# A change to a kernel

A Trainium2 kernel in Tile. Each change is traced through the code before it is run; then its result is given, and at the end why.

## The inputs

From the reference program:

~~~python
kernel_name = 'mk_sandwich_d1_jaxref_r4_06d1b7'
~~~

The reference program's inputs, by name, type and shape:

~~~text
L0_attn_x: float32 [8, 512, 256]
L0_attn_in_proj_w: float32 [1024, 256]
L0_attn_conv_w: float32 [512, 1, 4]
L0_attn_conv_b: float32 [512]
L0_attn_x_proj_w: float32 [33, 512]
L0_attn_dt_proj_w: float32 [512, 1]
L0_attn_dt_proj_b: float32 [512]
L0_attn_A_log: float32 [512, 16]
L0_attn_D: float32 [512]
L0_attn_out_proj_w: float32 [256, 512]
L0_ffn_Wq: float32 [16, 256, 64]
L0_ffn_Wk: float32 [16, 256, 64]
L0_ffn_Wv: float32 [16, 8, 256, 64]
L0_ffn_Wo: float32 [16, 8, 64, 256]
L0_ffn_Wsel_v: float32 [16, 8, 256]
L0_ffn_Wsel_o: float32 [16, 8, 256]
L0_ffn_ln1_g: float32 [256]
L0_ffn_ln1_b: float32 [256]
L0_ffn_ln2_g: float32 [256]
L0_ffn_ln2_b: float32 [256]
L0_ffn_W1: float32 [256, 1024]
L0_ffn_b1: float32 [1024]
L0_ffn_W2: float32 [1024, 256]
L0_ffn_b2: float32 [256]
~~~

## The kernel

This version passes the check below. Parts that the changes do not touch are left out, as marked.

~~~python
import heapq
import math
from contextlib import ExitStack
import concourse.bass as bass
import concourse.tile as tile
from concourse import mybir
from concourse._compat import with_exitstack
from concourse.masks import make_identity
F32 = mybir.dt.float32
AF = mybir.ActivationFunctionType
ALU = mybir.AluOpType
AX = mybir.AxisListType
PSUM = bass.MemoryType.PSUM
P = 128
B, S, D = 8, 512, 256
ND = D // P
NT = S // P
DI, NS, KC = 512, 16, 4
NC = DI // P
NG = 2
H, HP, E, F = 16, 64, 8, 1024
NF = F // P
NROT, BASE = 32, 10000.0
EPS = 1e-5
X0 = 6.5
S0 = 0.99849881774
FAR = 1e30
LEAST = 0.5
NET, FIRST = -9, 0.2
NS_PER_COL = {"tensor_tensor_scan": 2.2, "reciprocal": 6.4, "bn_stats": 1.5}
MANUAL = {mybir.EngineType.PE, mybir.EngineType.DVE, mybir.EngineType.Activation, mybir.EngineType.Pool}
CW, CB, DTB, DD, AL = 0, 4, 5, 6, 7
NCH = AL + NS
class _Norm:
    def __init__(self, nc, vector, const, pool):
        self.nc, self.vector, self.pool = nc, vector, pool
        self.power = const.tile([P, NT], F32, name="minus_half")
        nc.gpsimd.memset(self.power, -0.5)
    def __call__(self, out, rows):
        nc, vector, n = self.nc, self.vector, len(rows)
        st = self.pool.tile([P, n, 6], F32, tag="ln_st", name="ln_st")
        mv = self.pool.tile([P, n, 2], F32, tag="ln_mv", name="ln_mv")
        rs = self.pool.tile([P, n], F32, tag="ln_rs", name="ln_rs")
        for i, r in enumerate(rows):
            vector.bn_stats(st[:, i, :], r)
            vector.bn_aggr(mv[:, i, :], st[:, i, :])
            yield 0.0
        vector.tensor_scalar(rs, mv[:, :, 1], EPS, None, ALU.add)
        nc.gpsimd.tensor_tensor(rs, rs, self.power[:, :n], ALU.pow)
        yield 1.5
        for i, r in enumerate(rows):
            vector.tensor_scalar(
                out[:, i, :], r, mv[:, i, 0:1], rs[:, i : i + 1], ALU.subtract, ALU.mult
            )
            yield 0.1
class _Order:
    def __init__(self):
        self.now, self.n, self.queue, self.rest = 0.0, 0, [], []
        self.here, self.vec = 0.0, 0.0
    def pe(self, us):
        self.now += us
        self.here = self.now
    def vector(self, us):
        self.vec = max(self.vec, self.here) + us
    def after(self, us, do):
        heapq.heappush(self.queue, (self.here + us, self.n, do))
        self.n += 1
    def then(self, us, do):
        heapq.heappush(self.queue, (max(self.here, self.vec) + us, self.n, do))
        self.n += 1
    def start(self, parts, rank, us=0.0):
        self.rest.append([self.here + us, rank, parts])
    def _part(self, r, at):
        self.here, vec = at, self.vec
        wait = next(r[2], None)
        if wait is None:
            self.rest.remove(r)
        else:
            r[0] = max(self.here, self.vec if self.vec > vec else 0.0) + wait
    def run(self, until=None):
        while until is None or not until():
            due = self.queue[0][0] if self.queue else self.now + FAR
            most = min(due, self.now)
            ready = [r for r in self.rest if r[0] <= most]
            if ready and self.vec < most - LEAST + 1e-6:
                r = min(ready, key=lambda r: r[1])
                self._part(r, max(r[0], self.vec))
            elif due <= self.now:
                self.here = due
                heapq.heappop(self.queue)[2]()
            else:
                self.here = self.now
                if until is None:
                    return
                times = [max(r[0], self.vec + LEAST) for r in self.rest] + [due]
                self.now = self.here = min(times)
class _Vector:
    def __init__(self, engine, order):
        self.engine, self.order = engine, order
    def __getattr__(self, name):
        def traced(*args, **kw):
            cols = max(math.prod(a.shape[1:]) for a in args if hasattr(a, "shape"))
            self.order.vector(0.1 + NS_PER_COL.get(name, 1.13) * 1e-3 * cols)
            return getattr(self.engine, name)(*args, **kw)
        return traced
# ... lines 106 to 126 left out
):
    nc = tc.nc
    const = ctx.enter_context(tc.tile_pool(name="const", bufs=1))
    small = ctx.enter_context(tc.tile_pool(name="small", bufs=3))
    ident = const.tile([P, P], F32, name="ident")
    make_identity(nc, ident)
    order_of = _Order()
    vector = _Vector(nc.vector, order_of)
    norm = _Norm(nc, vector, const, small)
    args = (x, m_in, m_chan, m_x, m_dt, m_out, wqk, wv, wo, wsel, w1, b1, w2, rows, rope, turn)
    _layers(tc, ident, order_of, vector, norm, *args, out)
def _layers(
    tc, ident, order_of, vector, norm, x, m_in, m_chan, m_x, m_dt, m_out, wqk, wv, wo, wsel, w1,
    b1, w2, rows, rope, turn, out,
):
    nc = tc.nc
    with ExitStack() as ctx:
        pool = lambda name, bufs, **kw: ctx.enter_context(tc.tile_pool(name=name, bufs=bufs, **kw))
        const = pool("const1", 1)
        wpool = pool("weights", 2)
        seq = pool("seq", 2)
        big = pool("big", 7)
        half = pool("half", 5)
        work = pool("work", 2)
        one = pool("one", 1)
        step = pool("step", 2)
        small = pool("small1", 4)
        psum = pool("psum", 3, space=PSUM)
        psum_a = pool("psum_a", 1, space=PSUM)
        x1_d = [tc.dram_tile([P, NT, D], F32, name=f"x1_d_{b}") for b in range(B)]
        go_d = [tc.dram_tile([H * E, S], F32, name=f"go_d_{b}") for b in range(B)]
        bc_d = [tc.dram_tile([2 * NS + 1, S], F32, name=f"bc_d_{b}") for b in range(B)]
        sz_d = [tc.dram_tile([NC // 2, P, 2, S], F32, name=f"sz_d_{b}") for b in range(B)]
        wqk_d = [tc.dram_tile([P, 2, ND, P], F32, name=f"wqk_d_{i}") for i in range(H // 2)]
        chan = const.tile([P, NC, NCH], F32, name="chan")
        w_x = const.tile([P, NC, 2 * NS + 1], F32, name="w_x")
        w_dt = const.tile([P, NC], F32, name="w_dt")
        decay = const.tile([P, NC, NS], F32, name="decay")
        w_sel = const.tile([P, ND, 2 * H * E], F32, name="w_sel")
        angle = const.tile([P, 2, 1, S], F32, name="angle")
        sign = const.tile([P, 1], F32, name="sign")
        b1_t = const.tile([P, NF], F32, name="b1_t")
        rows_t = const.tile([P, 4, D], F32, name="rows_t")
        g1, o1, g2, o2 = (rows_t[:, i : i + 1, :].to_broadcast([P, NT, D]) for i in range(4))
        order = const.tile([P, E], F32, name="order")
        for e in range(E):
            nc.gpsimd.memset(order[:, e : e + 1], float(E - e))
        def first_constants():
            nc.sync.dma_start(out=chan, in_=m_chan)
            nc.sync.dma_start(out=w_x, in_=m_x)
            nc.sync.dma_start(out=w_dt, in_=m_dt.rearrange("o (m p) -> p (o m)", p=P))
            nc.scalar.activation(decay, chan[:, :, AL : AL + NS], AF.Exp)
            nc.scalar.mul(decay, decay, -1.0)
        def later_constants():
            nc.sync.dma_start(out=w_sel, in_=wsel)
            nc.sync.dma_start(out=angle[:, :, 0, :], in_=rope)
            half_turn = half.tile([P, P], F32, tag="half", name="half_turn")
            nc.sync.dma_start(out=half_turn, in_=turn)
            nc.sync.dma_start(out=b1_t, in_=b1)
            nc.sync.dma_start(
                out=rows_t.rearrange("p r d -> p (r d)"),
                in_=rows[:, : 4 * D].to_broadcast([P, 4 * D]),
            )
            yield 8.0
            vector.tensor_reduce(sign, half_turn, AX.X, ALU.add)
            vector.tensor_scalar(angle[:, 1, 0, :], angle[:, 1, 0, :], sign, None, ALU.mult)
            for i in range(H // 2):
                w = wpool.tile([P, 2, ND, P], F32, tag="wqk", name=f"wqk_s_{i}")
                nc.sync.dma_start(out=w, in_=wqk[i])
                yield 6.0
                nc.scalar.mul(w[:, 0], w[:, 0], HP**-0.5)
                nc.sync.dma_start(out=wqk_d[i], in_=w)
        def banks(name):
            return psum.tile([P, 2, S], F32, tag="mm", name=name)
        def to_features(to, frm, name):
            ps = banks(f"ps_tr_{name}")
            for c in range(ND):
                for t in range(NT):
                    nc.tensor.transpose(ps[:, c, bass.ts(t, P)], frm[:, t, bass.ts(c, P)], ident)
            nc.scalar.copy(to, ps)
        das = [const.tile([P, NG, S], F32, name=f"da_{i}") for i in range(2)]
        for da in das:
            nc.gpsimd.memset(da[:, :, 0:1], 0.0)
        n = NT * 2 * H
        state = {}
        pe, after, then = order_of.pe, order_of.after, order_of.then
        def front(b):
            while b > 1 and not (b - 2 in gated and (b < 3 or b - 3 in finished)):
                yield 1.0
            xin = big.tile([P, NT, D], F32, tag="big", name=f"xin_{b}")
            nc.sync.dma_start(out=xin, in_=x[b].rearrange("(t p) d -> p t d", p=P))
            xn = big.tile([P, NT, D], F32, tag="big", name=f"xn_m_{b}")
            yield 5.0
            yield from norm(xn, [xin[:, t, :] for t in range(NT)])
            xt = one.tile([P, ND, S], F32, tag="xt_m", name=f"xt_m_{b}")
# ... lines 222 to 224 left out
            def project(m):
                w = wpool.tile([P, ND, 2 * P], F32, tag="w_m", name=f"w_in_{b}_{m}")
                nc.sync.dma_start(out=w, in_=m_in[:, :, m * P : (m + 2) * P])
                ps = banks(f"ps_in_{b}_{m}")
                for i in range(2):
                    for c in range(ND):
                        nc.tensor.matmul(
                            ps[:, i, :], lhsT=w[:, c, bass.ts(i, P)], rhs=xt[:, c, :],
                            start=(c == 0), stop=(c == ND - 1),
                        )
                pe(3.42)
                return ps
            def gate():
                for m in range(0, NC, 2):
                    ps = project(NC + m)
                    sz = big.tile([P, 2, S], F32, tag="big", name=f"sz_{b}_{m}")
                    nc.scalar.activation(sz, ps, AF.Silu)
                    nc.sync.dma_start(out=sz_d[b][m // 2], in_=sz)
                    yield 1.5
            raw = []
            for m in range(0, NC, 2):
                ps = project(m)
                raw.append(big.tile([P, 2, S], F32, tag="big", name=f"raw_{b}_{m}"))
                nc.scalar.copy(raw[-1], ps)
                yield 1.2
            while b == 1 and 0 not in through:
                yield 1.0
            xs = []
            for m in range(NC):
                if m % 2 == 0:
                    xs.append(big.tile([P, 2, S], F32, tag="big", name=f"xs_{b}_{m}"))
                src, to = raw[m // 2][:, m % 2, :], xs[-1][:, m % 2, :]
                tap = lambda k: chan[:, m, CW + k : CW + k + 1]
                vector.tensor_scalar(
                    to, src, tap(KC - 1), chan[:, m, CB : CB + 1], ALU.mult, ALU.add
                )
                for k in range(KC - 1):
                    yield 0.0
                    late = KC - 1 - k
                    vector.scalar_tensor_tensor(
                        to[:, late:], src[:, : S - late], tap(k), to[:, late:], ALU.mult, ALU.add
                    )
                yield 0.0
# ... lines 268 to 270 left out
            yield 3.6
            px = banks(f"ps_x_{b}")
            for m in range(NC):
                nc.tensor.matmul(
                    px[: 2 * NS + 1, 0, :], lhsT=w_x[:, m, :], rhs=xs[m // 2][:, m % 2, :],
                    start=(m == 0), stop=(m == NC - 1),
                )
            pe(3.42)
            bcd = half.tile([2 * NS + 1, S], F32, tag="half", name=f"bcd_{b}")
            nc.scalar.copy(bcd, px[: 2 * NS + 1, 0, :])
            nc.sync.dma_start(out=bc_d[b], in_=bcd)
            row = half.tile([P, S], F32, tag="half", name=f"row_{b}")
            nc.sync.dma_start(
                out=row, in_=bc_d[b][2 * NS : 2 * NS + 1, :].to_broadcast([P, S])
            )
            yield 1.0
            if b:
                yield from gate()
            yield 2.0
            us, lns = [], []
            for m in range(0, NC, 2):
                u = big.tile([P, 2, S], F32, tag="big", name=f"u_{b}_{m}")
                for i in range(2):
                    nc.scalar.activation(u[:, i, :], row, AF.Abs, **step_size(m + i))
                yield 1.4
                nc.scalar.activation(u, u, AF.Exp, scale=-1.0)
                us.append(u)
                yield 1.1
            for u in us:
                m = 2 * len(lns)
                ln = big.tile([P, 2, S], F32, tag="big", name=f"ln_{b}_{m}")
                lns.append(ln)
                nc.scalar.activation(ln, u, AF.Ln, bias=1.0)
                yield 2.4
                for i in range(2):
                    w = half.tile([P, S], F32, tag="half", name=f"w_{b}_{m + i}")
                    vector.tensor_scalar(w, u[:, i, :], 1.0, 1.0, ALU.add, ALU.subtract)
                    yield 0.0
                    vector.tensor_tensor(u[:, i, :], u[:, i, :], w, ALU.subtract)
                    yield 0.0
                vector.tensor_tensor(ln, ln, u, ALU.add)
                yield 0.0
            prepared[b] = xs, lns, row
            if b == 0:
                yield 9.0
                yield from gate()
        def step_size(m):
            return dict(scale=w_dt[:, m : m + 1], bias=chan[:, m, DTB : DTB + 1])
        def mamba(b):
            while b not in prepared or (b and b - 1 not in scanned):
                yield 0.5
            xs, lns, row = prepared[b]
            dt = one.tile([P, NC, S], F32, tag="dt", name=f"dt_{b}")
            dtx = one.tile([P, NC, S], F32, tag="dtx", name=f"dtx_{b}")
            for m in range(NC):
                nc.scalar.activation(dt[:, m, :], row, AF.Relu, **step_size(m))
                if m % 2:
                    yield 1.0
            for m in range(0, NC, 2):
                two = slice(m, m + 2)
                vector.tensor_tensor(dt[:, two], dt[:, two], lns[m // 2], ALU.add)
                yield 0.0
                vector.tensor_tensor(dtx[:, two], dt[:, two], xs[m // 2], ALU.mult)
                yield 0.1
            while b and b - 1 not in through:
                yield 0.5
            xc = one.tile([P, NC, S], F32, tag="xc", name=f"xc_{b}")
            for m in range(NC):
                nc.scalar.mul(xc[:, m, :], xs[m // 2][:, m % 2, :], chan[:, m, DD : DD + 1])
            def decays(k):
                g, m = k // NC * NG, k % NC
                for j in range(NG):
                    nc.scalar.activation(
                        das[k % 2][:, j, 1:S], dt[:, m, 1:S], AF.Exp,
                        scale=decay[:, m, g + j : g + j + 1],
                    )
            def add(k, h, j):
                nc.gpsimd.dma_start(out=xc[:, k % NC, :], in_=h[:, j, :], accum_op=ALU.add)
            scanning.add(b)
            if b + 1 < B:
                order_of.start(front(b + 1), 2 * b - 1 if b else FIRST)
                order_of.start(mamba(b + 1), 2 * (b + 1))
            steps = NS // NG * NC
            decays(0)
            hs = {}
            for k in range(steps):
                g, m = k // NC * NG, k % NC
                if m == 0:
                    bt = step.tile([P, NG, S], F32, tag="bt", name=f"bt_{b}_{g}")
                    ct = step.tile([P, NG, S], F32, tag="ct", name=f"ct_{b}_{g}")
                    for to, r in ((bt, g), (ct, NS + g)):
                        nc.sync.dma_start(
                            out=to.rearrange("p n s -> p (n s)"),
                            in_=bc_d[b][r : r + NG, :].rearrange("n s -> (n s)").unsqueeze(0)
                            .to_broadcast([P, NG * S]),
                        )
                h = hs[k] = step.tile([P, NG, S], F32, tag="h", bufs=4, name=f"h_{b}_{k}")
                vector.tensor_tensor(
                    h, bt, dtx[:, m : m + 1, :].to_broadcast([P, NG, S]), ALU.mult
                )
                if k + 1 < steps:
                    decays(k + 1)
                yield 0.0
                flat = h.rearrange("p n s -> p (n s)")
                vector.tensor_tensor_scan(
                    flat, das[k % 2].rearrange("p n s -> p (n s)"), flat, 0.0, ALU.mult, ALU.add
                )
                if k:
# ... lines 379 to 381 left out
                yield 0.0
                vector.tensor_tensor(h, h, ct, ALU.mult)
                yield 0.0
            add(steps - 1, hs[steps - 1], 0)
            add(steps - 2, hs[steps - 2], 1)
            scanned.add(b)
            while 0 < b < B - 1 and b + 1 not in prepared:
                yield 0.5
            sz = []
            for m in range(0, NC, 2):
                sz.append(big.tile([P, 2, S], F32, tag="big", name=f"sz_1_{b}_{m}"))
                nc.sync.dma_start(out=sz[-1], in_=sz_d[b][m // 2])
            xin = big.tile([P, NT, D], F32, tag="big", name=f"xin_1_{b}")
            nc.sync.dma_start(out=xin, in_=x[b].rearrange("(t p) d -> p t d", p=P))
            yield 5.2
            add(steps - 1, hs[steps - 1], 1)
            yield 3.5
            for m in range(0, NC, 2):
                vector.tensor_tensor(xc[:, m : m + 2], xc[:, m : m + 2], sz[m // 2], ALU.mult)
                yield 0.0
            yield 0.1
            w = []
            for m in range(0, NC, 2):
                w.append(wpool.tile([P, 2, D], F32, tag="w_m", name=f"w_out_{b}_{m}"))
                nc.sync.dma_start(out=w[-1], in_=m_out[:, m : m + 2, :])
            po = banks(f"ps_out_{b}").rearrange("p a (t d) -> p (a t) d", d=D)
            for t in range(NT):
                for m in range(NC):
                    nc.tensor.matmul(
                        po[:, t, :], lhsT=xc[:, m, bass.ts(t, P)], rhs=w[m // 2][:, m % 2, :],
                        start=(m == 0), stop=(m == NC - 1),
                    )
                pe(1.71)
# ... lines 415 to 417 left out
            x1 = big.tile([P, NT, D], F32, tag="big", name=f"x1_{b}")
# ... lines 419 to 426 left out
            xn = big.tile([P, NT, D], F32, tag="big", name=f"xn_{b}")
            yield from norm(xn, [x1[:, t, :] for t in range(NT)])
            xt = seq.tile([P, ND, S], F32, tag="xt", name=f"xt_{b}")
# ... lines 430 to 432 left out
            key = big.tile([P, n, E], F32, tag="big", name=f"key_{b}")
            s = big.tile([P, n, E], F32, tag="big", name=f"s_{b}")
# ... lines 435 to 449 left out
            gv = seq.tile([P, NT, H, E], F32, tag="gv", name=f"gv_{b}")
            gt = half.tile([P, NT, H, E], F32, tag="half", name=f"gt_{b}")
            which = "p (t g h) e -> p t g h e"
            def best(g, to):
# ... lines 454 to 458 left out
                a = half.tile([P, NT, H, E], F32, tag="half", name=f"a_{b}_{g}")
# ... lines 460 to 463 left out
                for k in range(2):
                    hit = half.tile([P, NT, H, E], F32, tag="half", name=f"hit_{b}_{g}_{k}")
                    top = small.tile([P, NT, H], F32, tag="top", bufs=1, name=f"top_{b}_{g}_{k}")
# ... lines 467 to 492 left out
        def heads(b, best, gt):
# ... lines 494 to 501 left out
            go = half.tile([P, S], F32, tag="half", name=f"go_{b}")
# ... lines 503 to 505 left out
        class Pair:
            def __init__(self, b, pair):
                self.b, self.pair, self.id = b, pair, f"{b}_{pair}"
                self.xt, self.gv = state[b]
                self.p, self.og = {}, {}
                self.done = set()
            def need(self, *what):
                order_of.run(lambda: self.done.issuperset(what))
            def project(self):
                w = wpool.tile([P, 2, ND, P], F32, tag="wqk", name=f"wqk_{self.id}")
                nc.sync.dma_start(out=w, in_=wqk_d[self.pair])
                ps = banks(f"ps_qk_{self.id}")
                for i in range(2):
                    for c in range(ND):
                        nc.tensor.matmul(
                            ps[:, i, :], lhsT=w[:, i, c, :], rhs=self.xt[:, c, :],
                            start=(c == 0), stop=(c == ND - 1),
                        )
                pe(3.42)
                after(0.05, lambda: self.turned(ps))
            def turned(self, ps):
                self.sin = work.tile([P, 2, S], F32, tag="p", name=f"sin_{self.id}")
                vector.tensor_tensor(
                    self.sin, ps, angle[:, 1].to_broadcast([P, 2, S]), ALU.mult
                )
                self.qk = one.tile([P, 2, S], F32, tag="qk", name=f"qk_{self.id}")
                vector.tensor_tensor(
                    self.qk, ps, angle[:, 0].to_broadcast([P, 2, S]), ALU.mult
                )
                then(0.0, self.rotate)
            def rotate(self):
                for j in range(0, P, HP):
                    for to, frm in ((j, j + NROT // 2), (j + NROT // 2, j)):
                        nc.gpsimd.dma_start(
                            out=self.qk[to : to + NROT // 2].rearrange("p i s -> p (i s)"),
                            in_=self.sin[frm : frm + NROT // 2].rearrange("p i s -> p (i s)"),
                            accum_op=ALU.add,
                        )
                self.done.add("qk")
            def scores(self, t):
                self.need("qk")
                if t == 0:
                    self.pt = one.tile([P, 2, NT, S], F32, tag="pt", name=f"pt_{self.id}")
# ... lines 549 to 556 left out
                low = small.tile([P, 2], F32, tag="low", name=f"low_{self.id}_{t}")
                p = self.p[t] = work.tile([P, 2, S], F32, tag="p", name=f"p_{self.id}_{t}")
                total = small.tile([P, 2], F32, tag="total", name=f"total_{self.id}_{t}")
                def lowest():
                    vector.tensor_reduce(low, ps, AX.X, ALU.max, negate=True)
                    then(0.0, exponentials)
                def exponentials():
                    for j in range(2):
                        nc.scalar.activation(
                            p[:, j, :], ps[:, j, :], AF.Exp, bias=low[:, j : j + 1],
                            accum_out=total[:, j : j + 1],
                        )
                    after(2.0, scaled)
                def scaled():
                    vector.reciprocal(total, total)
                    for j in range(2):
                        nc.scalar.mul(p[:, j, :], p[:, j, :], total[:, j : j + 1])
                    self.done.add(("p", t))
# ... lines 575 to 584 left out
                def copied():
                    nc.scalar.copy(
                        self.pt[:, :, :, bass.ts(t, P)], pp.rearrange("p j (i q) -> p j i q", q=P)
                    )
                    self.done.add(("pt", t))
                after(0.05, copied)
            def values(self, k):
                if k == 0:
                    self.v = one.tile([P, 2, NT, HP], F32, tag="v", name=f"v_{self.id}")
                j, t = k // 2, k % 2 * 2
                if t == 0:
                    self.wv = wpool.tile([P, ND, E * HP], F32, tag="wv", name=f"wv_{self.id}_{j}")
# ... lines 597 to 606 left out
            def weighted(self, k, ps):
                j, t = k // 2, k % 2 * 2
                ve = work.tile([P, 2, E, HP], F32, tag="ve", name=f"ve_{self.id}_{k}")
# ... lines 610 to 620 left out
            def attend(self):
                self.need(*((of, t) for of in ("pt", "v") for t in range(NT)))
                po = banks(f"ps_o_{self.id}")
                for t in range(NT):
                    for j in range(2):
                        nc.tensor.matmul(
                            po[j * HP : j * HP + HP, 0, :], lhsT=self.v[:, j, t, :],
                            rhs=self.pt[:, j, t, :], start=(t == 0), stop=(t == NT - 1),
                        )
                pe(4.4)
                self.o = one.tile([P, 1, S], F32, tag="o", name=f"o_{self.id}")
                nc.scalar.copy(self.o, po[:, 0:1, :])
                after(0.8, lambda: self.weigh(0))
                after(0.9, lambda: self.weigh(1))
            def weigh(self, q):
                gb = wpool.tile([P, 2, S], F32, tag="gb", name=f"gb_{self.id}_{q}")
                for j in range(2):
                    r = (2 * self.pair + j) * E + 2 * q
                    nc.sync.dma_start(
                        out=gb[j * HP : j * HP + HP].rearrange("p e s -> p (e s)"),
                        in_=go_d[self.b][r : r + 2, :].rearrange("e s -> (e s)")
                        .unsqueeze(0).to_broadcast([HP, 2 * S]),
                    )
                og = self.og[q] = work.tile([P, 2, S], F32, tag="og", name=f"og_{self.id}_{q}")
                vector.tensor_tensor(og, self.o.to_broadcast([P, 2, S]), gb, ALU.mult)
            def add_output(self, k):
                if self.pair == 0 and k == 0:
                    sums[self.b] = psum_a.tile([P, ND, S], F32, tag="sum", name=f"ps_a_{self.b}")
                pa, q, i = sums[self.b], k // 2, k % 2
                order_of.run(lambda: q in self.og)
                if i == 0:
                    w = self.wo = wpool.tile(
                        [P, 2, D], F32, tag="wo", name=f"wo_{self.id}_{q}"
                    )
                    for j in range(2):
                        nc.sync.dma_start(
                            out=w[j * HP : j * HP + HP],
                            in_=wo[2 * self.pair + j][:, q, :].rearrange("(i p) d -> p i d", i=2),
                        )
                for c in range(ND):
                    nc.tensor.matmul(
                        pa[:, c, :], lhsT=self.wo[:, i, bass.ts(c, P)], rhs=self.og[q][:, i, :],
                        start=(self.pair == 0 and k == 0),
                        stop=(self.pair == H // 2 - 1 and k == E - 1),
                    )
                pe(1.71)
                if i == 1 and q + 2 < E // 2:
                    after(0.05, lambda: self.weigh(q + 2))
        def feed_forward(b, pa):
            xt, _ = state.pop(b)
            acc = big.tile([P, ND, S], F32, tag="big", name=f"acc_{b}")
            vector.tensor_tensor(acc, xt, pa, ALU.add)
            summed.add(b)
            yield 0.1
            while b + 1 < B and not (b + 1 in gated and (b + 2 == B or b + 2 in scanning)):
                yield 1.0
            ps = banks(f"ps_acc_{b}")
            ps = ps.rearrange("p a (t d) -> p (a t) d", d=D)
            for t in range(NT):
                for c in range(ND):
                    nc.tensor.transpose(ps[:, t, bass.ts(c, P)], acc[:, c, bass.ts(t, P)], ident)
            pe(1.05)
            y = big.tile([P, NT, D], F32, tag="big", name=f"y_{b}")
            nc.scalar.copy(y, ps)
            yield 1.2
            yield from norm(y, [y[:, t, :] for t in range(NT)])
            vector.tensor_tensor(y, y, g1, ALU.mult)
            yield 0.0
            vector.tensor_tensor(y, y, o1, ALU.add)
            yield 0.1
            yt = big.tile([P, ND, S], F32, tag="big", name=f"yt_{b}")
            to_features(yt, y, f"f_{b}")
            pe(1.05)
            yield 1.2
            b2 = half.tile([P, 1, D], F32, tag="half", name=f"b2_{b}")
            nc.sync.dma_start(out=b2[:, 0, :], in_=rows[:, 4 * D :].to_broadcast([P, D]))
            vector.tensor_tensor(y, y, b2.to_broadcast([P, NT, D]), ALU.add)
            for k in range(2):
                w = big.tile([P, ND, F // 2], F32, tag="big", name=f"w1_{b}_{k}")
                nc.sync.dma_start(out=w, in_=w1[:, :, k * F // 2 : (k + 1) * F // 2])
                hid = []
                for f in range(0, NF // 2, 2):
                    ps = banks(f"ps_f1_{b}_{k}_{f}")
                    h = big.tile([P, 2, S], F32, tag="big", name=f"hid_{b}_{k}_{f}")
                    for i in range(2):
                        at = k * NF // 2 + f + i
                        for c in range(ND):
                            nc.tensor.matmul(
                                ps[:, i, :], lhsT=w[:, c, bass.ts(f + i, P)], rhs=yt[:, c, :],
                                start=(c == 0), stop=(c == ND - 1),
                            )
                        pe(1.71)
                        nc.scalar.activation(
                            h[:, i, :], ps[:, i, :], AF.Relu, bias=b1_t[:, at : at + 1]
                        )
                    hid.append(h)
                    yield 6.0
                w = big.tile([P, NF // 2, D], F32, tag="big", name=f"w2_{b}_{k}")
                nc.sync.dma_start(out=w, in_=w2[:, k * NF // 2 : (k + 1) * NF // 2, :])
                ps = banks(f"ps_f2_{b}_{k}").rearrange("p a (t d) -> p (a t) d", d=D)
                for t in range(NT):
                    for f in range(NF // 2):
                        nc.tensor.matmul(
                            ps[:, t, :], lhsT=hid[f // 2][:, f % 2, bass.ts(t, P)], rhs=w[:, f, :],
                            start=(f == 0), stop=(f == NF // 2 - 1),
                        )
                    pe(1.71)
                    if t == 1:
                        yield 0.0
                yield 0.1
                vector.tensor_tensor(y, y, ps, ALU.add)
                yield 4.0
            z = big.tile([P, NT, D], F32, tag="big", name=f"z_{b}")
            x1 = big.tile([P, NT, D], F32, tag="big", name=f"x1_f_{b}")
            nc.sync.dma_start(out=x1, in_=x1_d[b])
            yield from norm(z, [y[:, t, :] for t in range(NT)])
            vector.tensor_tensor(z, z, g2, ALU.mult)
            yield 0.0
            vector.tensor_tensor(z, z, o2, ALU.add)
            yield 0.0
            yield from norm(z, [z[:, t, :] for t in range(NT)])
            vector.tensor_tensor(z, z, x1, ALU.add)
            nc.sync.dma_start(out=out[b].rearrange("(t p) d -> p t d", p=P), in_=z)
            finished.add(b)
        sums, prepared = {}, {}
        scanning, scanned, through, gated, summed, finished = (set() for _ in range(6))
        def follow(b, pair):
            b, pair = (b, pair + 1) if pair + 1 < H // 2 else (b + 1, 0)
            if b < B:
                order_of.run(lambda: b in state)
                pairs[b, pair] = Pair(b, pair)
                pairs[b, pair].project()
        def ahead(n, following):
            for part in (
                "v0", "s0", 0, 1, "v1", "s1", 2, 3, "t0", "s2", "v2", "t1", "s3", 4, 5, "v3", "t2",
                following, 6, "t3", 7,
            ):
                if isinstance(part, int):
                    if last:
                        last.add_output(part)
                elif isinstance(part, str):
                    {"v": n.values, "s": n.scores, "t": n.turn_over}[part[0]](int(part[1]))
                else:
                    part()
                order_of.run()
        last = None
        with tc.manual_schedule(engines=MANUAL):
            first = front(0)
            order_of.start(first, 0, next(first))
            order_of.start(mamba(0), 0)
            first_constants()
            order_of.run(lambda: 0 in scanning)
            order_of.start(later_constants(), NET)
            order_of.run(lambda: 0 in state)
            pairs = {}
            follow(-1, H // 2 - 1)
            for b in range(B):
                for pair in range(H // 2):
                    now = pairs.pop((b, pair))
                    ahead(now, lambda: follow(b, pair))
                    if pair == 0 and b:
                        order_of.start(feed_forward(b - 1, sums[b - 1]), NET)
                    order_of.run(lambda: b in gated)
                    now.attend()
                    order_of.run()
                    last = now
            for k in range(E):
                last.add_output(k)
                order_of.run()
            order_of.start(feed_forward(B - 1, sums[B - 1]), NET)
            order_of.run(lambda: not (order_of.queue or order_of.rest))
def _constants(np):
    half = NROT // 2
    inv = np.float32(BASE) ** (-np.arange(half, dtype=np.float32) / np.float32(half))
    ang = inv[:, None] * np.arange(S, dtype=np.float32)[None, :]
    cos, sin = np.ones((HP, S), np.float32), np.zeros((HP, S), np.float32)
    cos[:NROT] = np.tile(np.cos(ang), (2, 1))
    sin[:NROT] = np.tile(np.sin(ang), (2, 1))
    rope = np.stack([np.tile(cos, (2, 1)), np.tile(sin, (2, 1))], 1)
    turn = np.zeros((P, P), np.float32)
    for h in range(2):
        for i in range(half):
            a, b = h * HP + i, h * HP + half + i
            turn[b, a] = -1.0
            turn[a, b] = 1.0
    return rope, turn
def _laid_out(np, v):
    v = {k: np.asarray(a) for k, a in v.items()}
    m = {k[len("L0_attn_"):]: a for k, a in v.items() if k.startswith("L0_attn_")}
    f = {k[len("L0_ffn_"):]: a for k, a in v.items() if k.startswith("L0_ffn_")}
    def blocks(a):
        return np.moveaxis(a.reshape(-1, P, *a.shape[1:]), 0, 1)
    chan = np.concatenate(
        [m["conv_w"][:, 0, :]] + [m[k][:, None] for k in ("conv_b", "dt_proj_b", "D")] + [m["A_log"]], 1
    )
    x_rows = np.concatenate([m["x_proj_w"][1:], m["x_proj_w"][:1]], 0)
    qk = np.stack([f["Wq"], f["Wk"]], 0).reshape(2, H // 2, 2, ND, P, HP)
    qk = qk.transpose(1, 4, 0, 3, 2, 5).reshape(H // 2, P, 2, ND, P)
    wv = f["Wv"].reshape(H, E, ND, P, HP).transpose(0, 3, 2, 1, 4).reshape(H, P, ND, E * HP)
    wo = f["Wo"].reshape(H, E // 2, P, D).transpose(0, 2, 1, 3)
# ... lines 821 to 840 left out
def kernel(**inputs):
# ... lines 842 to 846 left out
    for name, a in _laid_out(np, inputs).items():
# ... lines 848 to 850 left out
        args.append(nc.dram_tensor(f"in_{name}_dram", a.shape, dt, kind="ExternalInput").ap())
    args.append(nc.dram_tensor("out_dram", (B, S, D), F32, kind="ExternalOutput").ap())
# ... lines 853 to 857 left out
~~~

## The check

Each version is built for the chip and then run in the instruction-level simulator with its race detector on. The run must end, and the outputs must be finite and agree with the reference within bounds. A version can fail by a data race, a semaphore race, a deadlock, NaN or inf, wrong values, a read of memory that it has not written, or a refusal by the build. The simulator fills memory that was never written with NaN and refuses most reads of bytes that still belong to an earlier tile. Tile gives a tile its slot at its first write; tiles of one tag take their slots in the order in which the code first writes them, while other ready work may be reordered; a deadlock over slots is found when the kernel is built.

## Change 1, to the kernel above

~~~diff
--- before.py
+++ after.py
@@ -26,7 +26,7 @@
 S0 = 0.99849881774
 FAR = 1e30
 LEAST = 0.5
-NET, FIRST = -9, 0.2
+NET, EAGER = -9, 3
 NS_PER_COL = {"tensor_tensor_scan": 2.2, "reciprocal": 6.4, "bn_stats": 1.5}
 MANUAL = {mybir.EngineType.PE, mybir.EngineType.DVE, mybir.EngineType.Activation, mybir.EngineType.Pool}
 CW, CB, DTB, DD, AL = 0, 4, 5, 6, 7
@@ -36,7 +36,7 @@
         self.nc, self.vector, self.pool = nc, vector, pool
         self.power = const.tile([P, NT], F32, name="minus_half")
         nc.gpsimd.memset(self.power, -0.5)
-    def __call__(self, out, rows):
+    def __call__(self, out, rows, scalar=None):
         nc, vector, n = self.nc, self.vector, len(rows)
         st = self.pool.tile([P, n, 6], F32, tag="ln_st", name="ln_st")
         mv = self.pool.tile([P, n, 2], F32, tag="ln_mv", name="ln_mv")
@@ -48,6 +48,16 @@
         vector.tensor_scalar(rs, mv[:, :, 1], EPS, None, ALU.add)
         nc.gpsimd.tensor_tensor(rs, rs, self.power[:, :n], ALU.pow)
         yield 1.5
+        if scalar:
+            off = self.pool.tile([P, n], F32, tag="ln_off", name="ln_off")
+            vector.scalar_tensor_tensor(off, mv[:, :, 0], -1.0, rs, ALU.mult, ALU.mult)
+            yield 0.1
+            for i, r in enumerate(rows):
+                scalar.activation(
+                    out[:, i, :], r, AF.Identity, scale=rs[:, i : i + 1], bias=off[:, i : i + 1]
+                )
+                yield 0.5
+            return
         for i, r in enumerate(rows):
             vector.tensor_scalar(
                 out[:, i, :], r, mv[:, i, 0:1], rs[:, i : i + 1], ALU.subtract, ALU.mult
@@ -157,6 +167,7 @@
         go_d = [tc.dram_tile([H * E, S], F32, name=f"go_d_{b}") for b in range(B)]
         bc_d = [tc.dram_tile([2 * NS + 1, S], F32, name=f"bc_d_{b}") for b in range(B)]
         sz_d = [tc.dram_tile([NC // 2, P, 2, S], F32, name=f"sz_d_{b}") for b in range(B)]
+        ob_d = tc.dram_tile([1, NT, D], F32, name="ob_d")
         wqk_d = [tc.dram_tile([P, 2, ND, P], F32, name=f"wqk_d_{i}") for i in range(H // 2)]
         chan = const.tile([P, NC, NCH], F32, name="chan")
         w_x = const.tile([P, NC, 2 * NS + 1], F32, name="w_x")
@@ -166,8 +177,9 @@
         angle = const.tile([P, 2, 1, S], F32, name="angle")
         sign = const.tile([P, 1], F32, name="sign")
         b1_t = const.tile([P, NF], F32, name="b1_t")
-        rows_t = const.tile([P, 4, D], F32, name="rows_t")
-        g1, o1, g2, o2 = (rows_t[:, i : i + 1, :].to_broadcast([P, NT, D]) for i in range(4))
+        rows_t = const.tile([P, 3, D], F32, name="rows_t")
+        g1, g2, o2 = (rows_t[:, i : i + 1, :].to_broadcast([P, NT, D]) for i in range(3))
+        o1 = const.tile([P, ND], F32, name="o1")
         order = const.tile([P, E], F32, name="order")
         for e in range(E):
             nc.gpsimd.memset(order[:, e : e + 1], float(E - e))
@@ -183,11 +195,21 @@
             half_turn = half.tile([P, P], F32, tag="half", name="half_turn")
             nc.sync.dma_start(out=half_turn, in_=turn)
             nc.sync.dma_start(out=b1_t, in_=b1)
+            nc.sync.dma_start(out=rows_t[:, 0, :], in_=rows[:, :D].to_broadcast([P, D]))
             nc.sync.dma_start(
-                out=rows_t.rearrange("p r d -> p (r d)"),
-                in_=rows[:, : 4 * D].to_broadcast([P, 4 * D]),
+                out=rows_t[:, 1:].rearrange("p r d -> p (r d)"),
+                in_=rows[:, 2 * D : 4 * D].to_broadcast([P, 2 * D]),
             )
+            nc.sync.dma_start(
+                out=o1, in_=rows[:, D : 2 * D].rearrange("o (c p) -> p (o c)", p=P)
+            )
+            ob = half.tile([1, 2, D], F32, tag="half", name="ob")
+            nc.sync.dma_start(out=ob[:, 0], in_=rows[:, D : 2 * D])
+            nc.sync.dma_start(out=ob[:, 1], in_=rows[:, 4 * D :])
             yield 8.0
+            vector.tensor_tensor(ob[:, 0], ob[:, 0], ob[:, 1], ALU.add)
+            for t in range(NT):
+                nc.sync.dma_start(out=ob_d[:, t], in_=ob[:, 0])
             vector.tensor_reduce(sign, half_turn, AX.X, ALU.add)
             vector.tensor_scalar(angle[:, 1, 0, :], angle[:, 1, 0, :], sign, None, ALU.mult)
             for i in range(H // 2):
@@ -247,7 +269,7 @@
                 raw.append(big.tile([P, 2, S], F32, tag="big", name=f"raw_{b}_{m}"))
                 nc.scalar.copy(raw[-1], ps)
                 yield 1.2
-            while b == 1 and 0 not in through:
+            while 0 < b < EAGER and b - 1 not in through:
                 yield 1.0
             xs = []
             for m in range(NC):
@@ -287,7 +309,7 @@
             if b:
                 yield from gate()
             yield 2.0
-            us, lns = [], []
+            us, ws, lns = [], [], []
             for m in range(0, NC, 2):
                 u = big.tile([P, 2, S], F32, tag="big", name=f"u_{b}_{m}")
                 for i in range(2):
@@ -295,20 +317,19 @@
                 yield 1.4
                 nc.scalar.activation(u, u, AF.Exp, scale=-1.0)
                 us.append(u)
-                yield 1.1
+                w = big.tile([P, 2, S], F32, tag="big", name=f"w_{b}_{m}")
+                nc.scalar.activation(w, u, AF.Identity, bias=1.0)
+                ws.append(w)
+                yield 2.1
             for u in us:
                 m = 2 * len(lns)
                 ln = big.tile([P, 2, S], F32, tag="big", name=f"ln_{b}_{m}")
                 lns.append(ln)
                 nc.scalar.activation(ln, u, AF.Ln, bias=1.0)
                 yield 2.4
-                for i in range(2):
-                    w = half.tile([P, S], F32, tag="half", name=f"w_{b}_{m + i}")
-                    vector.tensor_scalar(w, u[:, i, :], 1.0, 1.0, ALU.add, ALU.subtract)
-                    yield 0.0
-                    vector.tensor_tensor(u[:, i, :], u[:, i, :], w, ALU.subtract)
-                    yield 0.0
-                vector.tensor_tensor(ln, ln, u, ALU.add)
+                vector.scalar_tensor_tensor(u, ws[m // 2], -1.0, u, ALU.add, ALU.subtract)
+                yield 0.0
+                vector.tensor_tensor(ln, ln, u, ALU.subtract)
                 yield 0.0
             prepared[b] = xs, lns, row
             if b == 0:
@@ -320,6 +341,13 @@
             while b not in prepared or (b and b - 1 not in scanned):
                 yield 0.5
             xs, lns, row = prepared[b]
+            def decays(k):
+                g, m = k // NC * NG, k % NC
+                for j in range(NG):
+                    nc.scalar.activation(
+                        das[k % 2][:, j, 1:S], dt[:, m, 1:S], AF.Exp,
+                        scale=decay[:, m, g + j : g + j + 1],
+                    )
             dt = one.tile([P, NC, S], F32, tag="dt", name=f"dt_{b}")
             dtx = one.tile([P, NC, S], F32, tag="dtx", name=f"dtx_{b}")
             for m in range(NC):
@@ -332,26 +360,19 @@
                 yield 0.0
                 vector.tensor_tensor(dtx[:, two], dt[:, two], xs[m // 2], ALU.mult)
                 yield 0.1
+            decays(0)
             while b and b - 1 not in through:
                 yield 0.5
             xc = one.tile([P, NC, S], F32, tag="xc", name=f"xc_{b}")
             for m in range(NC):
                 nc.scalar.mul(xc[:, m, :], xs[m // 2][:, m % 2, :], chan[:, m, DD : DD + 1])
-            def decays(k):
-                g, m = k // NC * NG, k % NC
-                for j in range(NG):
-                    nc.scalar.activation(
-                        das[k % 2][:, j, 1:S], dt[:, m, 1:S], AF.Exp,
-                        scale=decay[:, m, g + j : g + j + 1],
-                    )
             def add(k, h, j):
                 nc.gpsimd.dma_start(out=xc[:, k % NC, :], in_=h[:, j, :], accum_op=ALU.add)
             scanning.add(b)
             if b + 1 < B:
-                order_of.start(front(b + 1), 2 * b - 1 if b else FIRST)
+                order_of.start(front(b + 1), 2 * b - 1 if b + 1 >= EAGER else 2 * b + 0.2)
                 order_of.start(mamba(b + 1), 2 * (b + 1))
             steps = NS // NG * NC
-            decays(0)
             hs = {}
             for k in range(steps):
                 g, m = k // NC * NG, k % NC
@@ -385,7 +406,7 @@
             add(steps - 1, hs[steps - 1], 0)
             add(steps - 2, hs[steps - 2], 1)
             scanned.add(b)
-            while 0 < b < B - 1 and b + 1 not in prepared:
+            while EAGER <= b + 1 < B and b + 1 not in prepared:
                 yield 0.5
             sz = []
             for m in range(0, NC, 2):
@@ -667,11 +688,15 @@
                 if i == 1 and q + 2 < E // 2:
                     after(0.05, lambda: self.weigh(q + 2))
         def feed_forward(b, pa):
+            def add_to(t, what):
+                nc.gpsimd.dma_start(out=t, in_=what, accum_op=ALU.add)
             xt, _ = state.pop(b)
             acc = big.tile([P, ND, S], F32, tag="big", name=f"acc_{b}")
-            vector.tensor_tensor(acc, xt, pa, ALU.add)
+            nc.scalar.copy(acc, pa)
+            yield 1.2
+            add_to(acc, xt)
             summed.add(b)
-            yield 0.1
+            yield 6.0
             while b + 1 < B and not (b + 1 in gated and (b + 2 == B or b + 2 in scanning)):
                 yield 1.0
             ps = banks(f"ps_acc_{b}")
@@ -683,18 +708,20 @@
             y = big.tile([P, NT, D], F32, tag="big", name=f"y_{b}")
             nc.scalar.copy(y, ps)
             yield 1.2
-            yield from norm(y, [y[:, t, :] for t in range(NT)])
+            yield from norm(y, [y[:, t, :] for t in range(NT)], nc.scalar)
+            yield 0.6
             vector.tensor_tensor(y, y, g1, ALU.mult)
-            yield 0.0
-            vector.tensor_tensor(y, y, o1, ALU.add)
             yield 0.1
             yt = big.tile([P, ND, S], F32, tag="big", name=f"yt_{b}")
-            to_features(yt, y, f"f_{b}")
+            ps = banks(f"ps_tr_f_{b}")
+            for c in range(ND):
+                for t in range(NT):
+                    nc.tensor.transpose(ps[:, c, bass.ts(t, P)], y[:, t, bass.ts(c, P)], ident)
             pe(1.05)
-            yield 1.2
-            b2 = half.tile([P, 1, D], F32, tag="half", name=f"b2_{b}")
-            nc.sync.dma_start(out=b2[:, 0, :], in_=rows[:, 4 * D :].to_broadcast([P, D]))
-            vector.tensor_tensor(y, y, b2.to_broadcast([P, NT, D]), ALU.add)
+            for c in range(ND):
+                nc.scalar.activation(yt[:, c, :], ps[:, c, :], AF.Identity, bias=o1[:, c : c + 1])
+            add_to(y, ob_d.rearrange("o t d -> o (t d)").to_broadcast([P, NT * D]))
+            yield 1.4
             for k in range(2):
                 w = big.tile([P, ND, F // 2], F32, tag="big", name=f"w1_{b}_{k}")
                 nc.sync.dma_start(out=w, in_=w1[:, :, k * F // 2 : (k + 1) * F // 2])
@@ -703,13 +730,14 @@
                     ps = banks(f"ps_f1_{b}_{k}_{f}")
                     h = big.tile([P, 2, S], F32, tag="big", name=f"hid_{b}_{k}_{f}")
                     for i in range(2):
-                        at = k * NF // 2 + f + i
                         for c in range(ND):
                             nc.tensor.matmul(
                                 ps[:, i, :], lhsT=w[:, c, bass.ts(f + i, P)], rhs=yt[:, c, :],
                                 start=(c == 0), stop=(c == ND - 1),
                             )
-                        pe(1.71)
+                    pe(3.42)
+                    for i in range(2):
+                        at = k * NF // 2 + f + i
                         nc.scalar.activation(
                             h[:, i, :], ps[:, i, :], AF.Relu, bias=b1_t[:, at : at + 1]
                         )
@@ -727,27 +755,29 @@
                     pe(1.71)
                     if t == 1:
                         yield 0.0
-                yield 0.1
-                vector.tensor_tensor(y, y, ps, ALU.add)
+                part = big.tile([P, NT, D], F32, tag="big", name=f"part_{b}_{k}")
+                nc.scalar.copy(part, ps)
+                yield 1.2
+                add_to(y, part)
                 yield 4.0
+            yield 2.0
             z = big.tile([P, NT, D], F32, tag="big", name=f"z_{b}")
-            x1 = big.tile([P, NT, D], F32, tag="big", name=f"x1_f_{b}")
-            nc.sync.dma_start(out=x1, in_=x1_d[b])
-            yield from norm(z, [y[:, t, :] for t in range(NT)])
+            yield from norm(z, [y[:, t, :] for t in range(NT)], nc.scalar)
+            yield 0.6
             vector.tensor_tensor(z, z, g2, ALU.mult)
             yield 0.0
             vector.tensor_tensor(z, z, o2, ALU.add)
             yield 0.0
-            yield from norm(z, [z[:, t, :] for t in range(NT)])
-            vector.tensor_tensor(z, z, x1, ALU.add)
+            yield from norm(z, [z[:, t, :] for t in range(NT)], nc.scalar)
+            yield 0.6
+            add_to(z, x1_d[b])
             nc.sync.dma_start(out=out[b].rearrange("(t p) d -> p t d", p=P), in_=z)
             finished.add(b)
         sums, prepared = {}, {}
         scanning, scanned, through, gated, summed, finished = (set() for _ in range(6))
         def follow(b, pair):
             b, pair = (b, pair + 1) if pair + 1 < H // 2 else (b + 1, 0)
-            if b < B:
-                order_of.run(lambda: b in state)
+            if b in state and (b, pair) not in pairs:
                 pairs[b, pair] = Pair(b, pair)
                 pairs[b, pair].project()
         def ahead(n, following):
@@ -778,16 +808,22 @@
                 for pair in range(H // 2):
                     now = pairs.pop((b, pair))
                     ahead(now, lambda: follow(b, pair))
-                    if pair == 0 and b:
+                    if pair == 0 and last:
                         order_of.start(feed_forward(b - 1, sums[b - 1]), NET)
                     order_of.run(lambda: b in gated)
                     now.attend()
                     order_of.run()
                     last = now
-            for k in range(E):
-                last.add_output(k)
-                order_of.run()
-            order_of.start(feed_forward(B - 1, sums[B - 1]), NET)
+                if (b + 1, 0) not in pairs:
+                    for k in range(E):
+                        last.add_output(k)
+                        order_of.run()
+                        follow(b, pair)
+                    order_of.start(feed_forward(b, sums[b]), NET)
+                    last = None
+                if b + 1 < B:
+                    order_of.run(lambda: b + 1 in state)
+                    follow(b, pair)
             order_of.run(lambda: not (order_of.queue or order_of.rest))
 def _constants(np):
     half = NROT // 2
~~~

### Trace

1. Hunks in order.
 - Constants: `FIRST` becomes `EAGER = 3`.
 - Norm: optional ScalarE path with small tag `ln_off` [P,4].
 - DRAM `ob_d` [1,4,256]; `rows_t` shrinks to three rows; `o1` becomes a [P,2] column; half tile `ob` [1,2,256].
 - Front: the wait on `through` covers b=1 and 2; `ws` tiles on tag `big`; the log correction uses one fused op.
 - Mamba: `decays(0)` moves ahead of the `through` wait; ranks and the end-of-scan wait change.
 - Feed-forward: copies plus accumulating DMAs replace vector adds; the o1 bias is fused after the transposes; `part` on `big`.
 - Driver: `follow`, the end of each batch, and `last = None`.

2. Norm arithmetic. `off` = (mean · -1) · rs, and Identity gives rs·r - mean·rs, which equals the old (r - mean)·rs. `scale` and `bias` are [P,1] slices, legal for ACTIVATE. `off` is written on the vector engine before ScalarE reads it, and Tile places the wait. In place, `z` to `z` reads and writes the same row elementwise. This closes.

3. Constants: who writes each byte? `rows_t[:, 0]` takes rows 0:256 (g1), and `rows_t[:, 1:]` takes 512:1024 (g2, o2). `o1` takes 256:512 as p, c with feature c·128+p. The transposed tile `ps[:, c, :]` holds features c·128+p, so bias `o1[:, c : c + 1]` matches. `ob[:, 0]` = o1 and `ob[:, 1]` = b2; their sum goes to `ob_d[:, t]` for t = 0..3, all 1024 elements. The residual formerly received y·g1 + o1 + b2. Now y holds y·g1 and receives o1+b2 by DMA, the same sum. Every byte is written before the first feed-forward.

4. Is the DMA `add_to(y, ob_d...to_broadcast([P, NT * D]))` legal? The destination is [128,4,256] and the source [128,1024], both 1024 elements per partition in the same linear order. Other broadcast loads flatten the destination first. The Trainium skill does not say that the two shapes must have equal rank. The data would be right; a rank check of the builder stays as a small open risk. Accumulation is issued from gpsimd, which the Trainium skill's DMA page requires (SWDGE only), and each destination element is named once. The repeated source is allowed.

5. Log correction. w = fl(u+1) comes from Identity with bias 1.0, a single-rounding affine. `(w + -1.0) - u` is the negative of u-(w-1), and `ln - u` subtracts it, giving ln + (u-(w-1)) as before. Here `m` is 0 then 2, so `ws[m // 2]` is 0 then 1. ScalarE's `Ln` reads u before vector overwrites it, a tracked WAR. Values agree.

6. `decays(0)` writes `das[0][:, :, 1:]` before `through`. The previous mamba's final scans are already emitted because the generator waited for `b - 1 in scanned`. `dt` is complete and updated by `vector.tensor_tensor(dt...)` above. Column 0 keeps its memset zero. Tile orders the write after the previous scan's read.

7. Accumulating DMAs. `acc` is written by scalar.copy(pa), then `xt` is added. The xt slot on `seq` is released after the DMA read. `y` accumulates ob, part 0 and part 1 serially on the same tile, each with tracked RAW/WAW. The skill warns that two accumulates on the same bytes lose updates unless the semaphore is waited; Tile generates that wait. `add_to(z, x1_d[b])` is followed by the output DMA reading z, again a tracked RAW. The transposes of y precede its accumulation in emission order, a tracked WAR.

8. PSUM. Tag `mm` has 3 buffers of 2 banks = 6, and `sum` takes 2, total 8 and unchanged. `ps_tr_f` has both halves read by the two activations. `ps_a_{b+1}` needs `ps_a_b` released by `nc.scalar.copy(acc, pa)`, the first part of feed_forward at rank -9. It is emitted in the runs before the next batch's pair 1 calls `add_output`.

9. Driver. For b=0 and pair=7, if 1 is in `state`, `follow` makes (1,0), the flush is skipped and `last` stays, as before. Otherwise eight `add_output` calls run, feed_forward(0) starts, `last` is None, and `run(lambda: b + 1 in state)` then `follow` create (1,0). The guard `(b, pair) not in pairs` stops a duplicate. In the next batch, `if pair == 0 and last` prevents a second feed_forward(0). At b=7, `8 in state` is false, so the flush runs once. In the middle, b=3 and pair=4: (3,5) is made once, and state[3] is popped only later.

10. Can the generators starve? front(3) waits for 1 gated and 0 finished. feed_forward(0) waits for 1 gated and 2 scanning. mamba(2) scans after prepared(2) and through(1). front(2) waits for 0 gated, then through(1). mamba(1) no longer waits for prepared(2), since `EAGER <= 2` is false, so there is no loop with front(2). mamba(2) waits for prepared(3), whose front needs finished(0), which follows scanning(2). No cycle.

11. Slots of `big`, 7. In front: xs 2 + us 2 + ws 2 + ln_0 1 = 7; then u_0 and w_0 go and ln_1 gives 6. It fits exactly if nobody else holds one. For fronts 3 to 7 the front waits for `b - 3 in finished`, so that feed-forward has ended; mamba(b-1) is in its scan, where xs and lns are already read. Tiles held: none.

12. Fronts 1 and 2 run after `through`, beside mamba's routing tiles `key` and `s`. The rank is 2b+0.2 against mamba's 2b, so mamba goes first, and the front must still do 16 vector operations, px and gate() before its u tiles. An `acc_0` emitted before front(2)'s peak would make 8. It requires batch 0's attention to end before prepared(2). Eight pairs of PE work, each with 3.42 + 13.7 of output + 4.4 plus scores and values, are long against a scan of 32 steps near 5 µs. The order appears to hold, but the routing lines and exact times are left out, so this margin is not provable.

13. Peak of feed-forward itself: y, yt, w, hid, hid = 5; with `part`, hid and w2 are already read. The x1 tile was removed, so the tail is smaller. Tag `half` loses four w tiles and gains the short `ob`.

14. Forecast: arithmetic, writers and tracked orders hold. The riskiest access is ln_2_0's slot in the full `big` pool, closed for later fronts by `b - 3 in finished` and for front 2 only by timing; a cycle there would be a deadlock. The rank mismatch in step 4 is the lesser risk. A pass is more likely than not.

Verdict before the run: it passes the check (chance of passing: 66 in 100).

### Result

The version deadlocked.

~~~text
DeadlockException: Deadlock detected!
Tile wo_1_0_2_3479 (needed by I-3480, InstDMACopy from kernel.py::677) is waiting for a slot of tag 'wo' of pool 'weights' (bufs=2); all of that tag's slots are held by wo_1_0_0_3365, wo_1_0_1_3407.
Tile bt_2_4_3865 (needed by I-3867, InstDMACopy from kernel.py::383) is waiting for a slot of tag 'bt' of pool 'step' (bufs=2); all of that tag's slots are held by bt_2_0_3496, bt_2_2_3731.
Tile ct_2_4_3866 (needed by I-3868, InstDMACopy from kernel.py::383) is waiting for a slot of tag 'ct' of pool 'step' (bufs=2); all of that tag's slots are held by ct_2_0_3497, ct_2_2_3732.
Tile w_in_3_4_4661 (needed by I-4662, InstDMACopy from kernel.py::249) is waiting for a slot of tag 'w_m' of pool 'weights' (bufs=2); all of that tag's slots are held by w_in_3_0_4457, w_in_3_2_4477.
Tile gb_1_0_2_3385 (needed by I-3386, InstDMACopy from kernel.py::660) is waiting for a slot of tag 'gb' of pool 'weights' (bufs=2); all of that tag's slots are held by gb_1_0_0_3342, gb_1_0_1_3347.
Tile wv_1_2_0_3634 (needed by I-3635, InstDMACopy from kernel.py::618) is waiting for a slot of tag 'wv' of pool 'weights' (bufs=2); all of that tag's slots are held by wv_1_1_0_3333, wv_1_1_1_3443.
Tile wqk_1_4_4208 (needed by I-4209, InstDMACopy from kernel.py::537) is waiting for a slot of tag 'wqk' of pool 'weights' (bufs=2); all of that tag's slots are held by wqk_1_2_3543, wqk_1_3_3887.
Tile ln_2_0_3299 (needed by I-3300, InstActivation from kernel.py::328) is waiting for a slot of tag 'big' of pool 'big' (bufs=7); all of that tag's slots are held by acc_0_2955, u_2_0_3254, u_2_2_3268, w_2_0_3258, w_2_2_3297, xs_2_0_3017, xs_2_2_3039.
If the tiles on a line above must be live at the same time, raise bufs= for their tag or give some of them another tag.
  line 889, in kernel: with tile.TileContext(nc) as tc:
~~~

## Trying a fix

Step 12 found this and step 14 named `ln_2_0`: xs, u and w of batch 2, two each, plus `acc_0` fill all 7 `big` slots. `acc_0`'s transposes wait for 2 in `scanning`, emitted after `ln_2_0`. The front must need fewer tiles; more slots would cost SBUF.

~~~diff
--- before.py
+++ after.py
@@ -310,5 +310,5 @@
                 yield from gate()
             yield 2.0
-            us, ws, lns = [], [], []
+            us, lns = [], []
             for m in range(0, NC, 2):
                 u = big.tile([P, 2, S], F32, tag="big", name=f"u_{b}_{m}")
@@ -318,17 +318,16 @@
                 nc.scalar.activation(u, u, AF.Exp, scale=-1.0)
                 us.append(u)
+                yield 1.1
+            for u in us:
+                m = 2 * len(lns)
                 w = big.tile([P, 2, S], F32, tag="big", name=f"w_{b}_{m}")
                 nc.scalar.activation(w, u, AF.Identity, bias=1.0)
-                ws.append(w)
-                yield 2.1
-            for u in us:
-                m = 2 * len(lns)
-                ln = big.tile([P, 2, S], F32, tag="big", name=f"ln_{b}_{m}")
-                lns.append(ln)
-                nc.scalar.activation(ln, u, AF.Ln, bias=1.0)
+                yield 1.0
+                vector.scalar_tensor_tensor(w, w, -1.0, u, ALU.add, ALU.subtract)
+                yield 0.0
+                nc.scalar.activation(u, u, AF.Ln, bias=1.0)
+                lns.append(u)
                 yield 2.4
-                vector.scalar_tensor_tensor(u, ws[m // 2], -1.0, u, ALU.add, ALU.subtract)
-                yield 0.0
-                vector.tensor_tensor(ln, ln, u, ALU.subtract)
+                vector.tensor_tensor(u, u, w, ALU.subtract)
                 yield 0.0
             prepared[b] = xs, lns, row
~~~

The log now overwrites u after the vector engine has read it, and one w lives at a time. The front's peak becomes two xs, two u and one w: 5, or 6 with an `acc` tile, below 7. The values stay the same. The changed yields can shift emission, and later batches can hold `acc` beside the `sz_1` and `xin_1` tiles, so a second slot cycle is the main risk. Chance of passing: 73 in 100.

The patched version passed the check.

The pass agrees with the count of 6, though the place where the patched version emits `acc_0` is not printed, and the forecast second slot cycle did not appear; the patched version was not run on a chip. It cures the fault: w, u and the log live in fewer tiles. Given up are the `ws` tiles written ahead of both logs and the separate `ln` tiles; each `Ln` now waits for the fused correction that reads u, where in the change that correction waited for `Ln`. The same code serves every batch, so no other printed place needs mending.

## Why change 1 failed

The rule comes from the code and the message: a slot is given at first write and `MANUAL` keeps each engine it lists in traced order, so a write must not need a slot whose release waits for that write, through data, slots or the traced order of an engine. Here `acc_0`'s transposes stand on PE behind the matmuls that read `wo_1_0_0_3365`, a tile that the message shows still held; their `og` comes from vector work traced after the stuck `Ln`. Before the change, w came from `half`, and the front's log stage peaked at two xs, two u and one ln, 5 of `bufs=7`, which left two slots for a paused generator's tile.

On a chip. The build stops while the instructions are being ordered, so no program exists and nothing reaches a chip.

The trace in hindsight. Steps 11 and 12 went wrong. Step 11 counted 7 and ended "Tiles held: none." for fronts 3 to 7, looking, of the feed-forwards, only at the one that `b - 3 in finished` covers. `feed_forward(b - 2)` can hold its acc tile until b is in `scanning`, so that gate does not close the count (no run reached those fronts with the peak of 7). Step 14 repeated the claim.

Step 12 found the right eighth tile but set it aside because the pairs "are long". The change makes front 2 wait while `b - 1 not in through`, so its xs tiles come late, likely after the whole scan of mamba 1 (the line that fills `through` is left out), while batch 0's attention runs alongside. The printed ids agree: `acc_0_2955` precedes `xs_2_0_3017`. Step 10 had written down that `feed_forward(0)` waits for 2 in `scanning`, yet closed on the generator conditions alone, without adding slots to that loop. Joining steps 10 and 11 gives 8 against 7 whenever `acc_0` comes first.

The rank doubt of step 4 is settled by the runs: the patched version keeps that DMA and passes.

To carry over. When a change adds tiles to a shared tag or delays the code that fills it, add to the peak every tile that another paused generator holds, and ask whether its release waits for the very stage being counted; do not let a guess at durations close a count one over `bufs`.
